# A change to a kernel

A Trainium2 kernel in raw Bass. Each change is traced through the code before it is run; then its result is given, and at the end why.

## The inputs

From the reference program:

~~~python
kernel_name = 'mk_gnn_preln_d2_gnn_r32_e39a25'
~~~

The reference program's inputs, by name, type and shape:

~~~text
x: float32 [3125, 128]
src: int32 [103125]
dst: int32 [103125]
edge_attr_64: float32 [103125, 64]
L0_gnn_W1: float32 [128, 256]
L0_gnn_a_src1: float32 [256]
L0_gnn_a_dst1: float32 [256]
L0_gnn_b1: float32 [256]
L0_gnn_W2: float32 [256, 128]
L0_gnn_a_src2: float32 [128]
L0_gnn_a_dst2: float32 [128]
L0_gnn_b2: float32 [128]
L1_gnn_W: float32 [128, 128]
L1_gnn_att_src: float32 [128]
L1_gnn_att_dst: float32 [128]
L1_gnn_bias: float32 [128]
L1_gnn_We: float32 [64, 128]
L1_gnn_be: float32 [128]
~~~

## The kernel

This version passes the check below. Parts that the changes do not touch are left out, as marked.

~~~python
from collections import namedtuple
from contextlib import ExitStack
import concourse.bass as bass
from concourse import mybir
def gat_stack_kernel(nc, x, edges, W1, a_src1, a_dst1, b1, W2, a_src2, a_dst2, b2,
                     W3, a_src3, a_dst3, b3, out):
    fp32, bf16 = mybir.dt.float32, mybir.dt.bfloat16
    i32, u8 = mybir.dt.int32, mybir.dt.uint8
    ALU, ACT, AX = mybir.AluOpType, mybir.ActivationFunctionType, mybir.AxisListType
    MAX_OVER_PARTITIONS = bass.bass_isa.ReduceOp.max
    N, D = x.shape
    E = edges.shape[0]
    H1 = W1.shape[1]
    KH = H1 // 128
    P = 125
    T = N // P
# ... lines 17 to 19 left out
    WG = NW // P
    TW = P // WQ
    SLOTS = 256
# ... lines 23 to 30 left out
    CT = 5
    NC = T // CT
    CD = CT * P
# ... lines 34 to 41 left out
    SPAN_LIMIT = 100.0
# ... lines 43 to 49 left out
    OH = COLS * WMAX * KC
    x_v = x.rearrange("(t p) f -> p t f", p=P)
# ... lines 52 to 57 stand in the diff
            return ctx.enter_context(nc.sbuf_tensor(name, shape, dt))
        def sem(name):
            return ctx.enter_context(nc.semaphore(name))
        C = sb("C", [P, NW * WC], u8)
        C5 = C[:, :].rearrange("p (c t n) -> p c t n", c=NC, t=T)
        xr = sb("xr", [P, T, D])
# ... lines 64 to 69 left out
        gathered = sb("gathered", [P, WG, SLOTS * 2], i32)
# ... lines 71 to 92 left out
        start_f = sb("start_f", [P, WG])
        start_i = sb("start_i", [P, WG], i32)
# ... lines 95 to 101 stand in the diff
        bn6c = sb("bn6c", [P, CT, 6])
        mvc = sb("mvc", [P, CT, 2])
# ... lines 104 to 108 left out
        ext = sb("ext", [P, 2])
        extg = [sb(f"extg{i}", [P, 2]) for i in range(2)]
        ext_all = sb("ext_all", [P, 2])
        wide_ext = [sb(f"wide_ext{i}", [P, 2]) for i in range(2)]
        spread = [sb(f"spread{i}", [P, 2]) for i in range(2)]
        within = sb("within", [P, 3])
        span = sb("span", [P, 3])
        a_neg = sb("a_neg", [P, T])
# ... lines 117 to 135 left out
        kappa = sb("kappa", [P, T])
        zk = sb("zk", [P, 3, CT])
# ... lines 138 to 143 stand in the diff
        NSL = WG * SLOTS
        def slot_plane(at):
# ... lines 146 to 180 left out
        def tiles(at, n=CT, width=P, rows=P):
            return ps[0:rows, at:at + 128 * n].rearrange("p (t c) -> p t c", c=128)[:, :, 0:width]
        def acc_at(t):
            return 512 * (t // 3) + HW * (t % 3)
        ROWU, TOP1, TOP0, WORK, NEW = 1024, 1664, 2304, 3072, 3072
# ... lines 186 to 222 left out
        half_out = [sem("half0_out"), sem("half1_out")]
# ... lines 224 to 235 left out
        ab0_ps = sem("ab0_ps")
        ab_ready = sem("ab_ready")
# ... lines 238 to 251 stand in the diff
        b2_added = sem("b2_added")
        b3_added = sem("b3_added")
        exps_ready = sem("exps_ready")
        g_done = sem("g_done")
        rinv_ready = sem("rinv_ready")
        ga_rows = sem("ga_rows")
        ga_ready = sem("ga_ready")
# ... lines 259 to 264 left out
        h_scaled = sem("h_scaled")
# ... lines 266 to 280 left out
        careful_scal = sem("careful_scal")
        kappa_one = sem("kappa_one")
# ... lines 283 to 288 stand in the diff
        rest_mx = sem("rest_mx")
        rest_p = sem("rest_p")
# ... lines 291 to 294 left out
        F = Steps(*(sem(name) for name in Steps._fields))
        K = Steps(*(sem("careful_" + name) for name in Steps._fields))
        N_WEIGHTS, N_CONSTS = 15, 7
        LAYERS = 3
        Q = LAYERS * NC
        AHEAD = 5
        PASS_AHEAD = 6
        FIRST = 4
        EARLY_TILES = 15
        LATE = 20
        FEAT_AT = (4, 4, 4, 4, 3)
        POOL_S = tuple(range(3, T, 2))
        NP = len(POOL_S)
# ... lines 308 to 312 left out
        BEFORE_LAST = (At(1, (3, 4, 5, 6), 6, (8, 9, 10), None, (14,), (12, 14, 19), (13, 16, 21), 17, 18),
                       At(1, (3, 4, 5, 6), 6, (8, 9, 10), (13, 14), (14, 19), (17, None, 19), (16, 19, 21), None, None))
# ... lines 315 to 321 stand in the diff
        def post_at(q):
            L = (q - 1) // NC
            return TURN[L] if turn(q) else BEFORE_LAST[L] if q % NC == NC - 1 and L < 2 else USUAL[L]
        def in_odd(k):
            return k >= AHEAD and k % 2 == 1
        LAST_ODD = max(k for k in range(T) if in_odd(k))
        def top_at(q, k):
            if turn(q) and k >= LATE:
                return (21, 21, 22, 22, 23)[k - LATE]
# ... lines 331 to 341 left out
        def pass_at(q, s):
            if turn(q) and s >= LATE:
                return q * T + 20 + (s - LATE) // 2
            return q * T + s - PASS_AHEAD
# ... lines 346 to 350 left out
        def _(sp):
            sp.dma_start(edge_sb[:, :, :], edges.rearrange("(p k) c -> p k c", p=P)).then_inc(edges_in, 16)
            sp.dma_start(xr[:, :, :], x_v).then_inc(x_in, 16)
            sp.dma_start(w1[:, :], W1).then_inc(weights_in, 16)
            sp.dma_start(w2[:, :, 0:D], W2.rearrange("(k p) f -> p k f", p=128)).then_inc(weights_in, 16)
            sp.dma_start(w3[:, 0:D], W3).then_inc(weights_in, 16)
            for k in range(KH):
                sp.dma_start(b1c[:, k:k + 1], b1[128 * k:128 * (k + 1)].unsqueeze(1)).then_inc(weights_in, 16)
            for i, a in enumerate((a_src1, a_dst1)):
                for k in range(KH):
                    sp.dma_start(av1[:, k, i:i + 1], a[128 * k:128 * (k + 1)].unsqueeze(1)).then_inc(weights_in, 16)
            for v, pair in ((av2, (a_src2, a_dst2)), (av3, (a_src3, a_dst3))):
                for i, a in enumerate(pair):
                    sp.dma_start(v[:, i:i + 1], a.unsqueeze(1)).then_inc(weights_in, 16)
            sp.dma_start(b2r[:, :], b2.unsqueeze(0).broadcast_to([P, D])).then_inc(weights_in, 16)
            sp.dma_start(b3r[:, :], b3.unsqueeze(0).broadcast_to([P, D])).then_inc(weights_in, 16)
            def store(c):
                sp.wait_ge(y_ready, c + 1)
                sp.dma_start(out_v[:, c * CT:(c + 1) * CT, :], xr[:, c * CT:(c + 1) * CT, :]).then_inc(out_done, 16)
            def write_lines(L, t0, t1):
                sp.wait_ge(g_done, LINES[L, t0])
                sp.dma_start(g_d[L, t0 * P:t1 * P].rearrange("(t p) -> p t", p=P), g_row[L % 2][:, t0:t1],
                             allow_slow_non_contiguous=True).then_inc(lines_stored, 16)
            def ga_load(q):
                L, c = q // NC, q % NC
                sp.wait_ge(lines_stored, 16 * LINES[L, 0 if L == 0 or c < EARLY_TILES // CT else EARLY_TILES])
                if q > 1:
                    sp.wait_ge(over_done, pool_no(q - 1, 0))
# ... lines 379 to 407 stand in the diff
                with sp.If(sp.value_load(general[0:1, 0:1], min_val=0, max_val=1)):
                    with sp.Fori(0, P) as b:
                        first = sp.snap(b * WQ * WQ)
                        sp.wait_ge(gen_plane, b + 1)
                        sp.dma_start(rest_d[:, :, bass.ds(first, WQ * WQ)],
                                     g_plane.rearrange("p (t d) -> p t d", t=T)).then_inc(gen_stored, 16)
                    sp.wait_ge(gen_stored, 16 * P + 1)
                    sp.wait_ge(counts_done, 1)
                    for L in range(LAYERS):
                        with sp.Fori(0, NC) as c:
                            with sp.Fori(0, T) as s:
                                tile, first = sp.snap(s + 0), sp.snap(c * CD)
                                sp.wait_ge(rest_pe, (L * NC + c) * T + s + 1)
# ... lines 421 to 427 stand in the diff
        @block.gpsimd
        def _(pool):
# ... lines 430 to 447 left out
            for i in range(WG):
                g.indirect_dma_start(gathered[:, i, 0:2 * REAL], None, edges,
                                     bass.IndirectOffsetOnAxis(ap=start_i[:, i:i + 1], axis=0)
                                     ).then_inc(gather_in, 16)
            def norm_scalars(S, var, mean, r, nb, half, n):
                g.tensor_scalar(r, var, EPS, None, ALU.add).then_inc(S.ln_pool, 1)
                pool.wait_ge(S.ln_pool, n + 1)
                g.tensor_tensor(r, r, half, ALU.pow).then_inc(S.ln_pool, 1)
                g.tensor_scalar(nb, mean, -1.0, None, ALU.mult).then_inc(S.ln_pool, 1)
                pool.wait_ge(S.ln_pool, n + 3)
# ... lines 458 to 466 stand in the diff
                width, margin = spread[L % 2][:, 0:1], spread[L % 2][:, 1:2]
                n = 5 * L
                pool.wait_ge(extg_ready, L + 1)
                g.tensor_tensor(width, most, least, ALU.add).then_inc(scal_lin, 1)
                g.tensor_scalar(sigma[L % 2][:, :], most, least, (1.0 - SLOPE) / 2, ALU.subtract,
                                ALU.mult).then_inc(scal_lin, 1)
                pool.wait_ge(scal_lin, n + 1)
                g.tensor_scalar(margin, width, 0.5 if L else 0.0, None, ALU.mult).then_inc(scal_lin, 1)
                pool.wait_ge(scal_lin, n + 3)
                g.tensor_scalar(wide_ext[L % 2][:, :], extg[L % 2][:, :], margin, None, ALU.add).then_inc(scal_lin, 1)
                pool.wait_ge(scal_lin, n + 4)
                g.tensor_scalar(tau_a[:, :], low, 0.3, None, ALU.mult).then_inc(scal_lin, 1)
                pool.wait_ge(scal_lin, n + 5)
                g.tensor_scalar(tau[L % 2][:, :], high, -0.7, tau_a[:, :], ALU.mult, ALU.add).then_inc(sig_ready, 1)
            def units(L, t0, t1):
                g.tensor_scalar(a_unit[L % 2][:, t0:t1], ab[L][:, t0:t1, 0], wide_ext[L % 2][:, 1:2], 1.0 / SPAN_LIMIT,
                                ALU.add, ALU.mult).then_inc(unit_ready, 1)
            def cuts(L, t0, t1):
                g.tensor_scalar(b_cut[L % 2][:, t0:t1], ab[L][:, t0:t1, 1], wide_ext[L % 2][:, 1:2], 1.0 - SLOPE,
                                ALU.min, ALU.mult).then_inc(cut_ready, 1)
            def backs(L, t0, t1, n):
                if t0 == 0:
                    pool.wait_ge(sig_ready, L + 1)
                    g.tensor_tensor(shift[L % 2][:, :], sigma[L % 2][:, :], tau[L % 2][:, :], ALU.add).then_inc(back_lin, 1)
# ... lines 491 to 497 left out
            def block_product(q, s):
                n, A = pool_no(q, s), slot[s]
                pool.wait_ge(rowmax_ok, n + 1)
                g.tensor_tensor(A, A, wide[n % 2], ALU.mult).then_inc(pool_done, 1)
            def scaled(S, q):
                pool.wait_ge(S.rz_ready, q + 1)
# ... lines 504 to 510 stand in the diff
                    scaled(S, q)
                    pool.wait_ge(S.raw_used, q + 1)
                    g.tensor_tensor(xc, xc, agg, ALU.add).then_inc(S.x_ready, 1)
                elif L == 1:
                    pool.wait_ge(S.ln_stats, c + 2)
                    pool.wait_ge(S.g_ready, c)
                    norm_scalars(S, mvc[:, :, 1], mvc[:, :, 0], rstd[:, 0:CT], nbias[:, 0:CT], neghalf[:, 0:CT], c * 3 + 3)
                elif part == 0:
                    scaled(S, q)
                elif part == 1:
                    pool.wait_ge(S.raw_used, q + 1)
                    g.tensor_tensor(xc, xc, agg, ALU.add).then_inc(S.res_lin, 1)
# ... lines 523 to 529 stand in the diff
                g.tensor_tensor(xc, xc, b3r[:, :].unsqueeze(1).broadcast_to([P, CT, D]), ALU.add).then_inc(b3_added, 1)
            pool.wait_ge(weights_in, 16 * N_WEIGHTS)
# ... lines 532 to 538 stand in the diff
            units(0, 0, T)
            backs(0, 0, T, 0)
# ... lines 541 to 554 stand in the diff
                            backs(L + 1, 0, EARLY_TILES, 2 * L + 1)
                    if turn(q):
                        if s == 3:
                            pool.wait_ge(F.new_sb, q - 1)
                            units(L, EARLY_TILES, LATE)
                        if s == 21:
                            pool.wait_ge(F.new_sb, q)
# ... lines 562 to 584 stand in the diff
                pool.wait_ge(K.ln_stats, 1)
                norm_scalars(K, mv[:, :, 1], mv[:, :, 0], rstd[:, :], nbias[:, :], neghalf[:, :], 0)
                pool.wait_ge(careful_g0, 1)
                g.tensor_tensor(xr[:, :, :], xr[:, :, :], b2r[:, :].unsqueeze(1).broadcast_to([P, T, D]),
                                ALU.add).then_inc(careful_b2, 1)
                pool.wait_ge(careful_b2, 1)
                for L in range(LAYERS):
                    pool.wait_ge(careful_ext, L + 1)
# ... lines 593 to 599 stand in the diff
        def _(dve):
# ... lines 601 to 615 left out
            v.tensor_scalar(start_f[:, :], ps[0:P, CNT:CNT + WG], float(SAMPLE), float(1 - SAMPLE),
                            ALU.mult, ALU.add).then_inc(start_lin, 1)
# ... lines 618 to 620 left out
            v.memset(hA[:, :, D:HW], 1.0).then_inc(h_ones, 1)
# ... lines 622 to 670 left out
            v.tensor_scalar(covers[:, :], ps[0:P, COV:COV + 1], float(E + N), None, ALU.is_equal)
            v.tensor_scalar(general[0:1, 0:1], ps[0:1, COV:COV + 1], float(E + N), None,
                            ALU.not_equal).then_inc(flag_ok, 1)
            def extremes(L, t0, t1):
                a = ab[L][:, t0:t1, 0]
                v.tensor_scalar(a_neg[:, t0:t1], a, -1.0, None, ALU.mult).then_inc(ext_lin, 1)
                last = v.tensor_reduce(ext[:, 0:1], a, AX.X, ALU.max)
                return last
# ... lines 679 to 685 stand in the diff
                extremes(L, 0, t1)
                dve.wait_ge(ext_lin, EXT_NO[L])
# ... lines 688 to 718 stand in the diff
            for t in range(2, T - 1):
# ... lines 720 to 725 stand in the diff
                n = q * (T + 1)
                odd = in_odd(s)
                at_ = TOP1 if odd else TOP0
                top = ps[0:P, at_:at_ + CD]
# ... lines 730 to 741 left out
            def join_tops(S, q):
                dve.wait_ge(S.top_done, q * (T + 1) + T)
                v.tensor_tensor(top_a, top_a, ps[0:P, TOP0:TOP0 + CD], ALU.max).then_inc(S.top_done, 1)
            def maxima(S, q, part, scale, low):
                tc = slice(q % NC * CT, (q % NC + 1) * CT)
                if part == 0:
                    dve.wait_ge(S.top_T, q + 1)
                    v.tensor_reduce(mu[:, :], tiles(WORK), AX.X, ALU.max).then_inc(S.top_max, 1)
# ... lines 750 to 811 left out
            def next_top(q, k):
                L = q // NC
                if turn(q) and k in (0, EARLY_TILES, LATE):
                    dve.wait_ge(unit_ready, 3 * L - 1 + (0, EARLY_TILES, LATE).index(k))
                top_step(F, a_unit[L % 2], q, k)
            def chunk(q):
                L, c = q // NC, q % NC
                for s in range(T):
# ... lines 820 to 826 left out
                    if q:
                        at_ = post_at(q)
                        for part in range(4):
                            if at_.chain[part] == s:
                                fast_maxima(q - 1, part)
                        if s in at_.z:
                            if s == at_.z[0]:
                                dve.wait_ge(kappa_ready, q)
                            sums_inverse(F, q - 1, at_.z.index(s))
# ... lines 836 to 838 left out
                            aggregate(F, q - 1)
# ... lines 840 to 846 stand in the diff
                            inverse_r(L, EARLY_TILES, LATE)
                        if s == 19:
# ... lines 849 to 856 stand in the diff
            def last_result():
                q = Q - 1
                for part in range(4):
                    fast_maxima(q, part)
                dve.wait_ge(kappa_ready, Q)
                for part in range(3):
                    sums_inverse(F, q, part)
                dve.wait_ge(F.rz_ready, Q)
                dve.wait_ge(b3_added, 1)
                for t in range(CT):
                    xt = xr[:, (NC - 1) * CT + t, :]
# ... lines 868 to 894 stand in the diff
                    n = [0]
# ... lines 896 to 984 left out
            def careful_chunk(q):
# ... lines 986 to 997 left out
                for s in range(T):
# ... lines 999 to 1002 left out
                    v.scalar_tensor_tensor(A, B, 2.0, C5[:, c, s, :], ALU.min, ALU.mult).then_inc(p_ready, 1)
# ... lines 1004 to 1007 left out
            def careful():
# ... lines 1009 to 1016 left out
                last.then_inc(K.ln_lin, 1)
                dve.wait_ge(K.ln_lin, 1)
                for t in range(T):
                    last = v.bn_aggr(mv[:, t, :], bn6[:, t, :])
                last.then_inc(K.ln_stats, 1)
                for L in range(LAYERS):
                    careful_scalars(L)
                    for c in range(NC):
# ... lines 1025 to 1030 stand in the diff
        def _(act):
            a_ = nc.scalar
            for one in (*half_out, gen_out, gen_mm, gen_stored, rest_pe):
                act.sem_inc(one, 1)
            act.wait_ge(prep_T, 1)
            a_.activation(w1T[:, :, :], ps[:, PREP:PREP + KH * 128].rearrange("p (k f) -> p k f", k=KH), ACT.Copy)
            a_.activation(w2T[:, :, :], ps[:, PREP + 256:PREP + 512].rearrange("p (k f) -> p k f", k=KH), ACT.Copy)
            a_.activation(w3T[:, :], ps[:, PREP + 512:PREP + 640], ACT.Copy).then_inc(prep_sb, 1)
# ... lines 1039 to 1042 left out
            a_.activation(w3[:, D:AW], ps[:, VEC + 6:VEC + 8], ACT.Copy).then_inc(prep_done, 1)
# ... lines 1044 to 1137 left out
            def move_sums(q, halves):
                if q:
                    act.wait_ge(F.raw_used, q)
                if halves:
                    act.wait_ge(acc_half, q + 1)
                else:
                    act.wait_ge(F.pe_done, (q + 1) * T)
                a_.activation(raw[:, 0:3, :], acc3[0], ACT.Copy).then_inc(raw_half, 1)
                if halves:
                    act.wait_ge(F.pe_done, (q + 1) * T)
                a_.activation(raw[:, 3:CT, :], acc3[1], ACT.Copy).then_inc(F.raw_ready, 1)
            def factors(q):
                c = q % NC
                act.wait_ge(back_ready, q + 1)
                a_.activation(kappa[:, c * CT:(c + 1) * CT], back[:, :], ACT.Exp).then_inc(kappa_ready, 1)
            def row_maximum(q, s):
                L, c, n, A = q // NC, q % NC, q * T + s, slot[s]
                k = pool_no(q, s)
                if s == POOL_S[0]:
                    if q:
                        act.wait_ge(ga_loaded, 16 * q)
                    else:
                        act.wait_ge(ga_ready, 1)
                    if turn(q):
                        act.wait_ge(rinv_ready, 3 * L - 1)
                if turn(q) and s - 2 < EARLY_TILES <= s:
                    act.wait_ge(rinv_ready, 3 * L)
                if turn(q) and s - 2 < LATE <= s:
                    act.wait_ge(rinv_ready, 3 * L + 1)
                if n >= RING:
                    act.wait_ge(F.pe_done, slot_free(n))
                a_.activation(A, ga[q % 2], ACT.Relu, bias=-1.0, scale=r_inv[L % 2][:, s:s + 1]).then_inc(over_done, 1)
                if k > 1:
                    act.wait_ge(pool_done, k - 1)
                a_.activation(wide[k % 2], C5[:, c, s, :], ACT.Copy)
                act.wait_ge(over_done, k + 1)
                a_.activation(A, A, ACT.Identity, bias=r_src[L % 2][:, s:s + 1],
                              scale=r_src[L % 2][:, s:s + 1]).then_inc(rowmax_ok, 1)
            def scale_features(L, s):
                if L:
                    act.wait_ge(F.pe_done, (L * NC - 1) * T + s + 1)
                a_.activation(hB3[:, s, :], hA[:, s, :], ACT.Copy, scale=e_src[L % 2][:, s:s + 1]).then_inc(h_scaled, 1)
            def chunk(q):
                L, c = q // NC, q % NC
                for s in range(T):
                    if q == 0 and s + FIRST < T:
                        scale_features(0, s + FIRST)
                    if q:
                        if s == 0:
                            move_sums(q - 1, True)
                        if s == post_at(q).kappa:
# ... lines 1189 to 1208 stand in the diff
                            act.wait_ge(exps_ready, EXPS[L, LATE])
                            for t in range(LATE, T):
                                scale_features(L, t)
                        if s == 22:
                            exps_dst(L, EARLY_TILES, T)
                    for i in (q, q + 1):
# ... lines 1215 to 1246 stand in the diff
                              bias=al).then_inc(out_sem, 1)
            def rest_steps(q):
                with act.If(act.value_load(general[0:1, 0:1], min_val=0, max_val=1)):
                    act.wait_ge(K.pe_done, q * T + LEAD)
# ... lines 1251 to 1254 left out
            def careful_sums(q):
                act.wait_ge(K.pe_done, (q + 1) * T)
                if q:
                    act.wait_ge(K.raw_used, q)
                a_.activation(raw[:, 0:3, :], acc3[0], ACT.Copy)
                a_.activation(raw[:, 3:CT, :], acc3[1], ACT.Copy).then_inc(K.raw_ready, 1)
            def careful_chunk(q):
                L, c = q // NC, q % NC
                act.wait_ge(K.rows_ready, q + 1)
                for s in range(T):
                    n = q * T + s
                    if n >= LEAD:
                        act.wait_ge(K.pe_done, n - (LEAD - 1))
# ... lines 1268 to 1276 left out
            def careful():
                act.drain().then_inc(arrived, 1)
                act.wait_ge(arrived, 5)
                act.wait_ge(K.ln_ready, 1)
# ... lines 1281 to 1285 left out
                act.wait_ge(h_ones, 1)
                for L in range(LAYERS):
                    if L:
                        act.wait_ge(K.new_sb, L * NC)
                        act.wait_ge(K.pe_done, L * NC * T)
                    a_.activation(hB3[:, :, :], hA[:, :, :], ACT.Copy).then_inc(h_copied, 1)
                    for c in range(NC):
                        careful_chunk(L * NC + c)
# ... lines 1294 to 1299 stand in the diff
        def _(pe):
            mm, tr = nc.tensor.matmul, nc.tensor.transpose
# ... lines 1302 to 1374 left out
            def fast_rows(q):
                L, c = q // NC, q % NC
                if c == 0:
                    pe.wait_ge(g_done, LINES[L, 0])
                elif L and c == EARLY_TILES // CT:
                    pe.wait_ge(g_done, LINES[L, EARLY_TILES])
                if q:
                    pe.wait_ge(prod_done, prod_no(q, 0))
                for t in range(CT):
                    if t == CT - 1 and q:
                        pe.wait_ge(F.top_done, q * (T + 1))
                    last = tr(ps[0:P, ROWU + 128 * t:ROWU + 128 * t + P],
                              g_row[L % 2][:, c * CT + t:c * CT + t + 1].broadcast_to([P, P]), ident[0:P, 0:P])
                last.then_inc(F.rows_ready, 1)
            def copied_rows():
                for t in range(CT):
                    last = tr(ps[0:P, work_at(t):work_at(t) + P],
                              g_row[0][:, t:t + 1].broadcast_to([P, P]), ident[0:P, 0:P])
                last.then_inc(ga_rows, 1)
# ... lines 1394 to 1462 left out
            def chunk(q):
                L, c = q // NC, q % NC
                for s in range(T):
                    if s in POOL_S:
                        pe.wait_ge(pool_done, pool_no(q, s) + 1)
                    else:
                        pe.wait_ge(prod_done, prod_no(q, s) + 1)
                    if c == 0:
                        pe.wait_ge(h_scaled, L * T + s + 1)
                    if s < T - 2:
                        products(slot[s], hB3[:, s, :], F.pe_done, s == 0, False, q if s == 0 else 0)
                    elif s == T - 1:
                        last_products(q)
                    if q:
                        if s == post_at(q).tops:
                            if 1 < q <= 2 * NC:
                                pe.wait_ge(F.new_sb, q - 1)
                            if q == 1:
                                pe.wait_ge(ga_ready, 1)
                            top_transpose(F, q - 1)
                        after_sums(F, q - 1, post_at(q), s)
                    if s == rows_at(q) and q < Q - 1:
                        fast_rows(q + 1)
                    if s == T - 1 and c == NC - 1:
# ... lines 1487 to 1508 stand in the diff
                    HAND = EX // U
                    pe.wait_ge(half_out[0], T + 1)
                    pe.wait_ge(half_out[1], T + 1)
# ... lines 1512 to 1525 left out
            def careful_rows(q):
# ... lines 1527 to 1533 left out
                last.then_inc(K.rows_ready, 1)
# ... lines 1535 to 1540 left out
            def careful_chunk(q):
# ... lines 1542 to 1544 left out
                if 1 <= q <= 2 * NC:
                    pe.wait_ge(K.new_sb, q - 1 if c else q)
                top_transpose(K, q)
                careful_rows(q)
                if q:
                    pe.wait_ge(K.raw_ready, q)
# ... lines 1551 to 1554 left out
                for s in range(T):
# ... lines 1556 to 1559 left out
                    if c:
                        after_sums(K, q - 1, USUAL[L], s)
            def careful():
# ... lines 1563 to 1566 left out
                for L in range(LAYERS):
                    for c in range(NC):
# ... lines 1569 to 1574 stand in the diff
    import numpy as np
# ... lines 1576 to 1596 left out
~~~

## The check

Each version is built for the chip and then run in the instruction-level simulator with its race detector on. The run must end, and the outputs must be finite and agree with the reference within bounds. A version can fail by a data race, a semaphore race, a deadlock, NaN or inf, wrong values, a read of memory that it has not written, or a refusal by the build. The simulator fills memory that was never written with NaN and refuses most reads of bytes that still belong to an earlier tile.

## Change 1, to the kernel above

~~~diff
--- before.py
+++ after.py
@@ -52,6 +52,7 @@
     out_v = out.rearrange("(t p) f -> p t f", p=P)
     rest_d = nc.dram_tensor("count_rest", (P, T, N), fp32).ap()
     g_d = nc.dram_tensor("g_lines", (3, T * P), fp32).ap()
+    ext_d = nc.dram_tensor("ext_lines", (5, 2 * P), fp32).ap()
     ctx = ExitStack()
     with ctx:
         def sb(name, shape, dt=fp32):
@@ -95,7 +96,6 @@
         covered = sb("covered", [P, 1])
         covers = sb("covers", [P, 1])
         general = sb("general", [1, 1], i32)
-        fast = sb("fast", [1, 3], i32)
         slow = sb("slow", [1, 1], i32)
         bn6 = sb("bn6", [P, T, 6])
         mv = sb("mv", [P, T, 2])
@@ -138,6 +138,7 @@
         rz = sb("rz", [P, CT])
         featT0 = sb("featT0", [D, CT * P])
         ga = [gathered[:, :, :].rearrange("p g e -> p (g e)").bitcast(fp32)[:, i * CD:(i + 1) * CD] for i in range(2)]
+        ext_rows = gathered[:, :, :].rearrange("p g e -> p (g e)").bitcast(fp32)[:, 2 * CD:2 * CD + 2 * P]
         sc_b = scratch[:, :].bitcast(bf16)
         win_dst = hA[:, :, :].rearrange("p t f -> p (t f)")[:, 0:NW]
         before = sc_b[0:P, 0:NS * NW].rearrange("p (k w) -> p k w", k=NS)
@@ -238,14 +239,14 @@
         h_ones = sem("h_ones")
         ext_lin = sem("ext_lin")
         ext_ready = sem("ext_ready")
+        ext_out = sem("ext_out")
+        ext_in = sem("ext_in")
         extg_ready = sem("extg_ready")
         scal_lin = sem("scal_lin")
         sig_ready = sem("sig_ready")
         unit_ready = sem("unit_ready")
         cut_ready = sem("cut_ready")
         back_low = sem("back_low")
-        ext_all_ready = sem("ext_all_ready")
-        all_lin = sem("all_lin")
         all_ready = sem("all_ready")
         within_lin = sem("within_lin")
         mode_ready = sem("mode_ready")
@@ -283,6 +284,7 @@
         arrived = sem("arrived")
         x_again = sem("x_again")
         y_ready = sem("y_ready")
+        careful_y = sem("careful_y")
         out_done = sem("out_done")
         rest_in = sem("rest_in")
         rest_e = sem("rest_e")
@@ -315,7 +317,7 @@
         TURN = (At(None, (1, 1, 2, 2), 3, (4, 5, 6), None, (11,), (8, 10, 15), (9, 12, 17), 12, 13),
                 At(None, (1, 1, 2, 2), 3, (4, 5, 6), (9, 10), (11, 15), (15, None, 18), (13, 16, 19), None, None))
         EXPS = {(0, 0): 1, (1, 0): 2, (1, EARLY_TILES): 3, (1, LATE): 4, (2, 0): 5, (2, EARLY_TILES): 6, (2, LATE): 7}
-        EXT_NO, WITHIN_NO = (1, 2, 4), (0, 1, 4)
+        EXT_NO = (1, 2, 4)
         LINES = {(0, 0): 1, (1, 0): 2, (1, EARLY_TILES): 3, (2, 0): 4, (2, EARLY_TILES): 5}
         def turn(q):
             return q and q % NC == 0
@@ -379,29 +381,33 @@
                     sp.wait_ge(ga_loaded, 16 * (q - 1))
                 sp.dma_start(ga[q % 2], g_d[L, c * CD:(c + 1) * CD].unsqueeze(0).broadcast_to([P, CD])
                              ).then_inc(ga_loaded, 16)
-            def layer(L):
-                sp.wait_ge(mode_ready, L + 1)
-                with sp.If(sp.value_load(fast[0:1, L:L + 1], min_val=0, max_val=1)):
-                    if L == 0:
-                        write_lines(0, 0, T)
-                        ga_load(1)
-                    ga_load(L * NC + 2)
-                    if L:
-                        write_lines(L, EARLY_TILES, T)
-                    ga_load(L * NC + 3)
-                    if L == LAYERS - 1:
-                        store(0)
-                    ga_load(L * NC + 4)
-                    if L < LAYERS - 1:
-                        write_lines(L + 1, 0, EARLY_TILES)
-                        ga_load((L + 1) * NC)
-                        ga_load((L + 1) * NC + 1)
-                        layer(L + 1)
-                    else:
-                        for c in range(1, NC):
-                            store(c)
-            layer(0)
+            def exchange(e):
+                sp.wait_ge(ext_ready, e + 1)
+                sp.dma_start(ext_d[e, :].rearrange("(p i) -> p i", i=2), ext[:, :]).then_inc(ext_out, 16)
+                sp.wait_ge(ext_out, 16 * (e + 1))
+                sp.dma_start(ext_rows, ext_d[e, :].unsqueeze(0).broadcast_to([P, 2 * P])).then_inc(ext_in, 16)
+            exchange(0)
+            write_lines(0, 0, T)
+            ga_load(1)
+            for L in range(LAYERS):
+                ga_load(L * NC + 2)
+                if L:
+                    exchange(2 * L)
+                    write_lines(L, EARLY_TILES, T)
+                ga_load(L * NC + 3)
+                if L == LAYERS - 1:
+                    store(0)
+                ga_load(L * NC + 4)
+                if L < LAYERS - 1:
+                    exchange(2 * L + 1)
+                    write_lines(L + 1, 0, EARLY_TILES)
+                    ga_load((L + 1) * NC)
+                    ga_load((L + 1) * NC + 1)
+                else:
+                    for c in range(1, NC):
+                        store(c)
             def careful():
+                sp.wait_ge(out_done, 16 * NC)
                 sp.drain().then_inc(arrived, 1)
                 sp.wait_ge(arrived, 5)
                 sp.dma_start(xr[:, :, :], x_v).then_inc(x_again, 16)
@@ -421,7 +427,10 @@
                                 sp.dma_start(rest_sb, rest_d[:, bass.ds(tile, 1), bass.ds(first, CD)].rearrange(
                                     "p t d -> p (t d)")).then_inc(rest_in, 16)
                 for c in range(NC):
-                    store(c)
+                    sp.wait_ge(careful_y, c + 1)
+                    sp.dma_start(out_v[:, c * CT:(c + 1) * CT, :], xr[:, c * CT:(c + 1) * CT, :]).then_inc(out_done, 16)
+                sp.wait_ge(out_done, 32 * NC)
+            sp.wait_ge(mode_ready, 1)
             with sp.If(sp.value_load(slow[0:1, 0:1], min_val=0, max_val=1)):
                 careful()
             sp.wait_ge(out_done, 16 * NC)
@@ -458,9 +467,6 @@
                 g.tensor_tensor(nb, nb, r, ALU.mult).then_inc(S.ln_ready, 1)
             pool.wait_ge(F.ln_stats, 1)
             norm_scalars(F, mv[:, :, 1], mv[:, :, 0], rstd[:, :], nbias[:, :], neghalf[:, :], 0)
-            def extremes(L):
-                pool.wait_ge(ext_ready, L + 1)
-                g.partition_all_reduce(extg[L % 2][:, :], ext[:, :], P, MAX_OVER_PARTITIONS).then_inc(extg_ready, 1)
             def scalars(L):
                 most, least = extg[L % 2][:, 0:1], extg[L % 2][:, 1:2]
                 high, low = wide_ext[L % 2][:, 0:1], wide_ext[L % 2][:, 1:2]
@@ -504,7 +510,7 @@
                 pool.wait_ge(S.feat_T, min(q, NC))
                 g.tensor_tensor(agg, raw[:, :, 0:D], rz[:, :].unsqueeze(2).broadcast_to([P, CT, D]),
                                 ALU.mult).then_inc(S.raw_used, 1)
-            def post(S, q, part):
+            def post(S, q, part, done):
                 L, c = q // NC, q % NC
                 xc = xr[:, c * CT:(c + 1) * CT, :]
                 if L == 1 and part == 0:
@@ -523,7 +529,7 @@
                 else:
                     pool.wait_ge(S.res_lin, c + 1)
                     g.tensor_tensor(xc, xc, b3r[:, :].unsqueeze(1).broadcast_to([P, CT, D]),
-                                    ALU.add).then_inc(y_ready, 1)
+                                    ALU.add).then_inc(done, 1)
             def last_bias():
                 xc = xr[:, (NC - 1) * CT:T, :]
                 pool.wait_ge(F.g_ready, NC)
@@ -532,7 +538,6 @@
             pool.wait_ge(g0_ready, 1)
             g.tensor_tensor(xr[:, :, :], xr[:, :, :], b2r[:, :].unsqueeze(1).broadcast_to([P, T, D]),
                             ALU.add).then_inc(b2_added, 1)
-            extremes(0)
             scalars(0)
             pool.wait_ge(scal_lin, 5)
             cuts(0, 0, T)
@@ -541,14 +546,12 @@
             pool.wait_ge(b2_added, 1)
             def chunk(q):
                 L, c = q // NC, q % NC
-                for s in range(T + 1):
+                for s in range(T):
                     if q and s in post_at(q).pool:
-                        post(F, q - 1, post_at(q).pool.index(s))
+                        post(F, q - 1, post_at(q).pool.index(s), y_ready)
                     if c == NC - 1 and L < LAYERS - 1:
-                        if s == 7:
-                            extremes(L + 1)
+                        if s == 11:
                             scalars(L + 1)
-                        if s == 9:
                             pool.wait_ge(scal_lin, 5 * (L + 2))
                             cuts(L + 1, 0, EARLY_TILES)
                             units(L + 1, 0, EARLY_TILES)
@@ -562,23 +565,12 @@
                             cuts(L, EARLY_TILES, T)
                             units(L, LATE, T)
                             backs(L, EARLY_TILES, T, 2 * L)
-                        if s == T:
-                            pool.wait_ge(ext_all_ready, L)
-                            g.partition_all_reduce(ext_all[:, :], ext[:, :], P, MAX_OVER_PARTITIONS).then_inc(all_ready, 1)
                     if q == Q - 1 and s == 22:
                         last_bias()
                     if s in POOL_S:
                         block_product(q, s)
-            def layer(L):
-                if L:
-                    chunk(L * NC)
-                pool.wait_ge(mode_ready, L + 1)
-                with pool.If(pool.value_load(fast[0:1, L:L + 1], min_val=0, max_val=1)):
-                    for c in range(1 if L else 0, NC):
-                        chunk(L * NC + c)
-                    if L < LAYERS - 1:
-                        layer(L + 1)
-            layer(0)
+            for q in range(Q):
+                chunk(q)
             def careful():
                 pool.drain().then_inc(arrived, 1)
                 pool.wait_ge(arrived, 5)
@@ -593,7 +585,8 @@
                     g.partition_all_reduce(extg[0][:, :], ext[:, :], P, MAX_OVER_PARTITIONS).then_inc(careful_extg, 1)
                     for c in range(NC):
                         for part in range((1, 2, 3)[L]):
-                            post(K, L * NC + c, part)
+                            post(K, L * NC + c, part, careful_y)
+            pool.wait_ge(mode_ready, 1)
             with pool.If(pool.value_load(slow[0:1, 0:1], min_val=0, max_val=1)):
                 careful()
         @block.vector
@@ -679,7 +672,7 @@
             def extremes_early(L):
                 if L:
                     dve.wait_ge(F.new_sb, (L - 1) * NC + EARLY_TILES // CT)
-                    dve.wait_ge(all_ready, L - 1)
+                    dve.wait_ge(ext_out, 16 * (2 * L - 1))
                 else:
                     dve.wait_ge(ab_ready, 1)
                 t1 = EARLY_TILES if L else T
@@ -688,31 +681,29 @@
                 v.tensor_reduce(ext[:, 1:2], a_neg[:, 0:t1], AX.X, ALU.max).then_inc(ext_ready, 1)
             def extremes_late(L):
                 dve.wait_ge(F.new_sb, L * NC)
-                dve.wait_ge(extg_ready, L + 1)
+                dve.wait_ge(ext_out, 16 * 2 * L)
                 extremes(L, EARLY_TILES, T)
                 dve.wait_ge(ext_lin, EXT_NO[L] + 1)
-                v.tensor_reduce(ext[:, 1:2], a_neg[:, EARLY_TILES:T], AX.X, ALU.max).then_inc(ext_all_ready, 1)
+                v.tensor_reduce(ext[:, 1:2], a_neg[:, EARLY_TILES:T], AX.X, ALU.max).then_inc(ext_ready, 1)
+            def over_nodes(e, into, done):
+                dve.wait_ge(ext_in, 16 * (e + 1))
+                v.tensor_reduce(into[:, :], ext_rows.rearrange("p (n i) -> p i n", i=2), AX.X, ALU.max).then_inc(done, 1)
             def set_mode(L):
-                n = WITHIN_NO[L]
-                width = spread[L % 2][:, 0:1]
+                width, ok = spread[L % 2][:, 0:1], within[:, 0:1]
                 if L:
                     dve.wait_ge(all_ready, L)
-                    v.tensor_scalar(within[:, 0:1], ext_all[:, 0:1], wide_ext[L % 2][:, 0:1], covers[:, :], ALU.is_le,
-                                    ALU.mult).then_inc(within_lin, 1)
-                    dve.wait_ge(within_lin, n + 1)
-                    v.tensor_scalar(within[:, 1:2], ext_all[:, 1:2], wide_ext[L % 2][:, 1:2], within[:, 0:1], ALU.is_le,
-                                    ALU.mult).then_inc(within_lin, 1)
-                    dve.wait_ge(within_lin, n + 2)
-                    v.tensor_scalar(within[:, 2:3], width, SPAN_LIMIT / 2, within[:, 1:2], ALU.is_le,
-                                    ALU.mult).then_inc(within_lin, 1)
-                    dve.wait_ge(within_lin, n + 3)
+                    for i in range(2):
+                        dve.wait_ge(within_lin, 3 * L - 2 + i)
+                        v.tensor_scalar(ok, ext_all[:, i:i + 1], wide_ext[L % 2][:, i:i + 1], ok, ALU.is_le,
+                                        ALU.mult).then_inc(within_lin, 1)
+                    dve.wait_ge(within_lin, 3 * L)
+                    v.tensor_scalar(ok, width, SPAN_LIMIT / 2, ok, ALU.is_le, ALU.mult).then_inc(within_lin, 1)
                 else:
                     dve.wait_ge(sig_ready, 1)
-                    v.tensor_scalar(within[:, 2:3], width, SPAN_LIMIT, covers[:, :], ALU.is_le,
-                                    ALU.mult).then_inc(within_lin, 1)
-                    dve.wait_ge(within_lin, 1)
-                v.tensor_scalar(fast[0:1, L:L + 1], within[0:1, 2:3], 0.0, None, ALU.not_equal)
-                v.tensor_scalar(slow[:, :], within[0:1, 2:3], 0.0, None, ALU.is_equal).then_inc(mode_ready, 1)
+                    v.tensor_scalar(ok, width, SPAN_LIMIT, covers[:, :], ALU.is_le, ALU.mult).then_inc(within_lin, 1)
+                if L == LAYERS - 1:
+                    dve.wait_ge(within_lin, 3 * L + 1)
+                    v.tensor_scalar(slow[:, :], within[0:1, 0:1], 0.0, None, ALU.is_equal).then_inc(mode_ready, 1)
             def inverse_r(L, t0, t1):
                 dve.wait_ge(exps_ready, EXPS[L, t0])
                 v.reciprocal(r_inv[L % 2][:, t0:t1], r_src[L % 2][:, t0:t1]).then_inc(rinv_ready, 1)
@@ -720,6 +711,7 @@
                 one_hots(t)
             extremes_early(0)
             one_hots(T - 1, 0)
+            over_nodes(0, extg[0], extg_ready)
             one_hots(T - 1, 1)
             def top_step(S, unit, q, s):
                 counts = C5[:, q % NC, s, :]
@@ -840,7 +832,9 @@
                     if c == NC - 1 and L < LAYERS - 1:
                         if s == 1:
                             extremes_early(L + 1)
-                        if s == 10:
+                        if s == 6:
+                            over_nodes(2 * L + 1, extg[(L + 1) % 2], extg_ready)
+                        if s == 12:
                             inverse_r(L + 1, 0, EARLY_TILES)
                     if turn(q):
                         if s == 5:
@@ -849,8 +843,9 @@
                             extremes_late(L)
                         if s == LATE:
                             inverse_r(L, LATE, T)
-                if turn(q):
-                    set_mode(L)
+                    if L and c == 1 and s == 2:
+                        over_nodes(2 * L, ext_all, all_ready)
+                        set_mode(L)
                 if q < Q - 1:
                     for k in range(AHEAD):
                         next_top(q + 1, k)
@@ -868,27 +863,16 @@
                     last = v.scalar_tensor_tensor(xt, raw[:, t, 0:D], rz[:, t:t + 1], xt, ALU.mult, ALU.add)
                 dve.wait_ge(y_ready, NC - 1)
                 last.then_inc(y_ready, 1)
-            def layer(L):
-                if L:
-                    chunk(L * NC)
-                else:
-                    inverse_r(0, 0, T)
-                    set_mode(0)
-                    dve.wait_ge(half_out[0], T + 1)
-                    dve.wait_ge(half_out[1], T + 1)
-                dve.wait_ge(mode_ready, L + 1)
-                with dve.If(dve.value_load(fast[0:1, L:L + 1], min_val=0, max_val=1)):
-                    if L == 0:
-                        dve.wait_ge(unit_ready, 1)
-                        for k in range(AHEAD):
-                            next_top(0, k)
-                    for c in range(1 if L else 0, NC):
-                        chunk(L * NC + c)
-                    if L < LAYERS - 1:
-                        layer(L + 1)
-                    else:
-                        last_result()
-            layer(0)
+            inverse_r(0, 0, T)
+            set_mode(0)
+            dve.wait_ge(half_out[0], T + 1)
+            dve.wait_ge(half_out[1], T + 1)
+            dve.wait_ge(unit_ready, 1)
+            for k in range(AHEAD):
+                next_top(0, k)
+            for q in range(Q):
+                chunk(q)
+            last_result()
             def general_counts():
                 dve.wait_ge(flag_ok, 1)
                 with dve.If(dve.value_load(general[0:1, 0:1], min_val=0, max_val=1)):
@@ -1025,6 +1009,7 @@
                         careful_chunk(L * NC + c)
                     for s in range(T):
                         careful_after(L * NC + NC - 1, s)
+            dve.wait_ge(mode_ready, 1)
             with dve.If(dve.value_load(slow[0:1, 0:1], min_val=0, max_val=1)):
                 careful()
         @block.scalar
@@ -1189,20 +1174,20 @@
                             factors(q - 1)
                         after_sums(F, q - 1, post_at(q), s)
                     if c == NC - 1 and L < LAYERS - 1:
-                        if s == 7:
+                        if s == 10:
                             act.wait_ge(sig_ready, L + 2)
                             exps_dst(L + 1, 0, EARLY_TILES)
                             exps_src(L + 1, 0, EARLY_TILES)
-                        if 9 <= s < 9 + EARLY_TILES:
-                            scale_features(L + 1, s - 9)
+                        if s > 10:
+                            scale_features(L + 1, s - 11)
                         if s == T - 1:
                             act.wait_ge(F.new_sb, q)
                             exps_src(L + 1, EARLY_TILES, LATE)
                     if turn(q):
-                        if s < LATE - EARLY_TILES:
+                        if s < LATE - EARLY_TILES + 1:
                             if s == 0:
                                 act.wait_ge(exps_ready, EXPS[L, EARLY_TILES])
-                            scale_features(L, EARLY_TILES + s)
+                            scale_features(L, EARLY_TILES - 1 + s)
                         if s == post_at(q).act[2]:
                             act.wait_ge(F.new_sb, q)
                             exps_src(L, LATE, T)
@@ -1215,32 +1200,22 @@
                         for p in POOL_S:
                             if i < Q and pass_at(i, p) == q * T + s:
                                 row_maximum(i, p)
-            def layer(L):
-                if L:
-                    chunk(L * NC)
-                act.wait_ge(mode_ready, L + 1)
-                with act.If(act.value_load(fast[0:1, L:L + 1], min_val=0, max_val=1)):
-                    if L == 0:
-                        act.wait_ge(half_out[0], T + 1)
-                        act.wait_ge(half_out[1], T + 1)
-                        act.wait_ge(exps_ready, 1)
-                        act.wait_ge(h_ones, 1)
-                        for s in range(FIRST):
-                            scale_features(0, s)
-                        act.wait_ge(rinv_ready, 1)
-                        act.wait_ge(ga_rows, 1)
-                        a_.activation(ga[0].rearrange("p (t n) -> p t n", n=P), tiles(WORK), ACT.Copy).then_inc(ga_ready, 1)
-                        for p in POOL_S:
-                            if pass_at(0, p) < 0:
-                                row_maximum(0, p)
-                    for c in range(1 if L else 0, NC):
-                        chunk(L * NC + c)
-                    if L < LAYERS - 1:
-                        layer(L + 1)
-                    else:
-                        move_sums(Q - 1, True)
-                        factors(Q - 1)
-            layer(0)
+            act.wait_ge(half_out[0], T + 1)
+            act.wait_ge(half_out[1], T + 1)
+            act.wait_ge(exps_ready, 1)
+            act.wait_ge(h_ones, 1)
+            for s in range(FIRST):
+                scale_features(0, s)
+            act.wait_ge(rinv_ready, 1)
+            act.wait_ge(ga_rows, 1)
+            a_.activation(ga[0].rearrange("p (t n) -> p t n", n=P), tiles(WORK), ACT.Copy).then_inc(ga_ready, 1)
+            for p in POOL_S:
+                if pass_at(0, p) < 0:
+                    row_maximum(0, p)
+            for q in range(Q):
+                chunk(q)
+            move_sums(Q - 1, True)
+            factors(Q - 1)
             def exps(A, B, a, al, out_sem):
                 a_.activation(A.rearrange("p (t n) -> p t n", n=P), tiles(ROWU), ACT.Exp, bias=a)
                 a_.activation(B.rearrange("p (t n) -> p t n", n=P), tiles(ROWV), ACT.Exp,
@@ -1294,6 +1269,7 @@
                     careful_sums(L * NC + NC - 1)
                     for s in range(T):
                         after_sums(K, L * NC + NC - 1, USUAL[L], s)
+            act.wait_ge(mode_ready, 1)
             with act.If(act.value_load(slow[0:1, 0:1], min_val=0, max_val=1)):
                 careful()
         @block.tensor
@@ -1487,22 +1463,12 @@
                         if L < LAYERS - 1:
                             pe.wait_ge(F.new_sb, q)
                         top_transpose(F, q)
-            def layer(L):
-                if L:
-                    chunk(L * NC)
-                else:
-                    pe.wait_ge(half_out[0], T + 1)
-                    pe.wait_ge(half_out[1], T + 1)
-                pe.wait_ge(mode_ready, L + 1)
-                with pe.If(pe.value_load(fast[0:1, L:L + 1], min_val=0, max_val=1)):
-                    if L == 0:
-                        fast_rows(0)
-                        copied_rows()
-                    for c in range(1 if L else 0, NC):
-                        chunk(L * NC + c)
-                    if L < LAYERS - 1:
-                        layer(L + 1)
-            layer(0)
+            pe.wait_ge(half_out[0], T + 1)
+            pe.wait_ge(half_out[1], T + 1)
+            fast_rows(0)
+            copied_rows()
+            for q in range(Q):
+                chunk(q)
             def general_counts():
                 pe.wait_ge(flag_ok, 1)
                 with pe.If(pe.value_load(general[0:1, 0:1], min_val=0, max_val=1)):
@@ -1569,6 +1535,7 @@
                         careful_chunk(L * NC + c)
                     for s in range(T):
                         after_sums(K, L * NC + NC - 1, USUAL[L], s)
+            pe.wait_ge(mode_ready, 1)
             with pe.If(pe.value_load(slow[0:1, 0:1], min_val=0, max_val=1)):
                 careful()
 def kernel(**inputs):
~~~

### Trace

1. Hunks in order.
- New DRAM `ext_d` (5, 250); `fast` is deleted.
- `ext_rows` aliases fp32 columns 1250 to 1500 of `gathered`.
- Semaphores `ext_out`, `ext_in` and `careful_y` are added; `ext_all_ready` and `all_lin` go.
- `WITHIN_NO` goes.
- SP: nested `layer` becomes a straight loop with `exchange(0..4)`; the careful part waits for `out_done` and stores under `careful_y`.
- Pool: both fast-path `partition_all_reduce` calls go; `post` gets `done`; scalars, cuts and units move to s == 11.
- DVE: waits on `ext_out`, new `over_nodes`, `set_mode` reworked with one `mode_ready`, `inverse_r` moves to s == 12.
- ACT: exponentials move to s == 10, scaling to s > 10 plus six turn steps.
- PE, ACT, DVE and Pool: the fast Ifs go, and `mode_ready` 1 is awaited before `slow`.

2. Does `ext_rows` fit? CT = 5 and P = 125 give CD = 625. T = 25 follows from `FEAT_AT` having five entries and `(21, 21, 22, 22, 23)[k - LATE]`. `gathered` is WG*512 words per partition. The two `ga` slices already need 1250, so WG is at least 3 and the width at least 1536. Column 1500 is inside, disjoint from `ga[0]` and `ga[1]`.

3. Shapes and values of an exchange. `ext` is [125, 2]; `ext_d[e, :]` of 250 splits as (p i) with i = 2, so both sides match. The load broadcasts 250 words to 125 partitions. `ext_rows.rearrange("p (n i) -> p i n", i=2)` is [125, 2, 125], and the reduction along X gives [125, 2]: column 0 the maximum of a, column 1 the maximum of -a. That is what the max all-reduce gave. All operands are SBUF fp32 on VectorE, which is legal.

4. DRAM and DMA order. Could the load read `ext_d` before the store lands? SP waits `ext_out, 16 * (e + 1)` between them. The Trainium skill's DMA page asks for exactly the full increment. Only one store is in flight on `ext_out`, because that wait precedes the next, and `ext_in` is similarly separated: load e+1 needs `ext_ready` e+2, which DVE issues only past `over_nodes(e)`.

5. Numbering. DVE produces early(0), early(1), late(1), early(2), late(2): `ext_ready` 1 to 5. SP runs exchanges 0; 1 in L=0; 2 and 3 in L=1; 4 in L=2. Overwriting `ext`: early(1) waits 16, late(1) 32, early(2) 48, late(2) 64, each the store of the previous contents. `over_nodes` reads e = 0, 1, 2, 3, 4 in chunks start, 4, 6, 9, 11. Does exchange e+1 overwrite `ext_rows` under a reader? Exchange 2 needs late(1) in chunk 5, after `over_nodes(1)` at chunk 4 s=6; exchange 3 needs chunk 9 s=1, after chunk 6 s=2. Ordered each time through DVE's FIFO and `ext_ready`.

6. `extg_ready` becomes 1, 2, 3 from e = 0, 1, 3, matching `pool.wait_ge(extg_ready, L + 1)`. `all_ready` becomes 1, 2, matching `dve.wait_ge(all_ready, L)`. `extg[0]` is rewritten in chunk 9, long after `scalars(0)` was followed by `unit_ready`, which DVE has waited for.

7. `within_lin`. L=0 makes 1. L=1 waits 1 and 2, then 3, ending at 4. L=2 waits 3*2-2 = 4 and 5, then 6, ending at 7; the final wait is 3*2+1 = 7. The in-place `ok` has one element per partition, its pointer scalars are both fp32, and each step waits for its predecessor. `wide_ext[1]` and `spread[1]` are read in chunk 6 and not rewritten later; the `[0]` pair is rewritten by `scalars(2)` in chunk 9, and read in chunk 11. No parity clash.

8. Can SP block the exchange? L=0: loads 1 to 4 need ACT passes through chunk 2 at most (`over_done` at `pool_no(3, 0)`), so exchange 1 is reachable before DVE's chunk 4 s=6. L=1: `ga_load(7)` needs all chunk-5 passes, the last at ACT chunk 5 s=21. None of these needs `over_nodes(2)` at DVE chunk 6 s=2. Late(1) sits before `LATE` in chunk 5. L=2 repeats this: `ga_load(12)` needs chunk 10, and `over_nodes(4)` comes in chunk 11. `store(0)` follows exchange 4, so no cycle there.

9. Cross-engine loop at chunk 4. ACT s=10 waits `sig_ready` 2, from Pool at s=11. Pool must first finish products 3, 5, 7, 9; the pass for 9 is at ACT step q*T+3. Pool then needs `extg_ready` from DVE s=6, and DVE does not need the new exponentials until s=12. ACT's passes up to row 15 depend on ring slots; `RING` is left out, but PE up to step 9 needs nothing from ACT s=10. PE's `fast_rows(5)` does need `g_done`, yet it also waits for all of DVE's products of chunk 4, so it is placed late (`rows_at` is left out). No cycle shows.

10. Scaling counts. s = 11..24 scale tiles 0..13; at the turn s = 0..5 scale 14..19; `LATE` tiles follow: 25 in order. Tile 14 waits `pe_done` (L*NC-1)*T+15, satisfied because `move_sums` precedes it with the full chunk. PE needs `h_scaled` for tile 14 only at step 14 of the turn chunk. `hA` tiles 0..14 are ready, since `sig_ready` follows the early `new_sb` wait.

11. Waits lost with the Ifs. PE keeps both `half_out` waits, and `fast_rows(0)` waits `g_done`, which lies downstream of the first exchange and scalars. ACT keeps `half_out`, `exps_ready`, `h_ones` and `rinv_ready`; `ga[0]` is written after those. DVE waits `half_out` and `unit_ready`. Pool products wait `rowmax_ok`. The mode gate adds nothing visible beyond these.

12. Does early use of `gathered` collide with edge data? Exchange 0 fires once DVE has passed the one-hots for t up to T-2; `one_hots(T - 1, 0)` and `(T - 1, 1)` still follow. Whether they read `gathered` or only slot planes is in left-out lines. The printed `slot_plane` suggests decoded planes, but that does not prove it.

13. Slow path. SP waits `out_done` 80 before reloading `xr`, and careful stores use `careful_y` and reach 160. Fast stores cannot be confused with them. `slow` is written once before `mode_ready` 1, and every engine waits for it. For inputs outside the span, the fast arithmetic now runs anyway, but ordinary inputs do not reach that.

14. Weighing. No printed count, order or operand fails. The riskiest new access is the DMA into `ext_rows`; the read side is closed by `dve.wait_ge(ext_in, 16 * (e + 1))`, the overwrite side by `sp.wait_ge(ext_ready, e + 1)`. The remaining doubt is the unseen last reader of `gathered`. The forecast is a pass.

Verdict before the run: it passes the check (chance of passing: 77 in 100).

### Result

The version failed with a data race.

~~~text
RaceCondition: Single-core race (core 0)
READ(e_src1) without proper synchronization with prior op WRITE(e_src1) which is Activation instruction #321, but this READ is only synchronized with Activation instructions through #316.
Prior Instruction I-7933 : ACT Activation out=[dt.float32@e_src1_set:[[25, 125], [1, 15]]] in=[dt.float32@ab1_set:[[50, 125], [2, 15]], dt.float32@tau1_set:[[1, 125], [1, 1]], 1, 0] func=ActivationFunctionType.Exp  update:S[exps_ready]++1
Current Instruction I-7935 : ACT Activation wait:S[pe_done]>=101 out=[dt.float32@hB_set:[[3225, 125], [1, 129]]] in=[dt.float32@hA_set:[[3225, 125], [1, 129]], 0, dt.float32@e_src1_set:[[25, 125], [1, 1]], 0] func=ActivationFunctionType.Copy  update:S[h_scaled]++1
~~~

## Trying a fix

The message names an ACT read of `e_src1` in the first `scale_features(1, 0)`: its wait, `pe_done` 101, is (1 * 5 - 1) * 25 + 1. The writer, also on ACT, is `exps_src(1, 0, EARLY_TILES)`, which raises `exps_ready`. Nothing printed between them makes ACT wait for that write. Before the change it ran at s == 7; `row_maximum(4, 13)`, pass step 13 - 6 = 7, followed in the same step, and its wait on its own `over_done` covered the write before scaling at s == 9. Moved to s == 10, it has no pass behind it: passes fall on odd steps, and at 11 scaling comes first. Layer 2 repeats this. A repair can wait for the write itself: `exps_ready` at `EXPS[L + 1, 0]`. Once, after the write, covers tiles 0 to 13; the turn already waits for `EXPS[L, EARLY_TILES]`.

~~~diff
--- before.py
+++ after.py
@@ -1179,4 +1179,5 @@
                             exps_dst(L + 1, 0, EARLY_TILES)
                             exps_src(L + 1, 0, EARLY_TILES)
+                            act.wait_ge(exps_ready, EXPS[L + 1, 0])
                         if s > 10:
                             scale_features(L + 1, s - 11)
~~~

`EXPS` gives 2 for layer 1 and 5 for layer 2, the ordinals of these writes if each `exps_src` raises the semaphore once, as the message suggests. The wait is for work ACT has already issued, so it adds no cycle between engines, and later increments come after it. The remaining risk is a second fault behind the first: the run stopped in chunk 4, so the late exchange, `set_mode` and the end of the kernel have not been proved. Chance of passing: 80 in 100.

The patched version passed the check.

The run confirms that waiting for the count of the write itself clears the fault; the patched version was not run on a chip. The patch cures it and keeps the whole change. It gives up only ACT starting work behind `exps_src` before that write ends, and no other printed place needs mending. "passes fall on odd steps" is too wide: the next chunk's rows 3 and 5 fall on steps 22 and 24, and row 21 of a turn chunk falls on step 20. Step 10 still has none.

## Why change 1 failed

What protected the scaling before was borrowed: `row_maximum` waits on its own later `over_done`, and that covered the exponentials through the FIFO.

The rule is that issue order on ScalarE or VectorE does not make a read after a write safe. It comes from the message and the Trainium skill's VectorE page, which measured stale reads, including a ScalarE accumulator output used as the next op's `scale`. Harm on a chip is possible here.

The trace in hindsight. Step 10 is where it went wrong. It counted tiles ("25 in order") and checked `pe_done`, `h_scaled` and `hA`, but never asked who orders `e_src` before its first reader. Step 9 had placed the exponentials at s = 10 and looked only for cycles. Step 11 found ACT's `exps_ready` wait for layer 0 and did not notice that layer L + 1 had none at its first scaling. Its remark that the mode gate "adds nothing visible" was not the fault: the patched version has no gate there either.

The printed code was enough to raise the question: `s == 10`, `if s > 10:`, the odd `POOL_S`, `q * T + s - PASS_AHEAD`, and the row-maximum loop placed after the scaling in each trip. The bodies of `exps_src` and `after_sums` are left out, and the message confirms that no wait in them covers the write. The turn branches do carry explicit `exps_ready` waits, which made the missing one visible.

Step 14's claim that no printed order fails is false. Step 12's doubt about `gathered` was no fault the check reports: the patched version keeps those lines.

To carry over. When same-engine instructions move to other loop steps, list each tile written and then read as an operand or `scale`, and recompute which wait lies between them. An ordering borrowed from another operation's self-wait, here in `row_maximum` on odd rows only, can vanish with a change of parity.
